# A change to a kernel

A Trainium2 kernel in raw Bass. Each change is traced through the code before it is run; then its result is given, and at the end why.

## The inputs

The reference program's inputs, by name, type and shape:

~~~text
x: float32 [8, 512, 512]
ctx_1024: float32 [8, 77, 512]
cond_1024: float32 [8, 512]
mask_BxS2_bf1: bool [8, 77]
mask_SxS_bk0: bool [512, 512]
L0_xcond_Wq: float32 [512, 512]
L0_xcond_bq: float32 [512]
L0_xcond_Wkv: float32 [512, 1024]
L0_xcond_bkv: float32 [1024]
L0_xcond_Wp: float32 [512, 512]
L0_xcond_bp: float32 [512]
L0_xcond_Wss_q: float32 [512, 1024]
L0_xcond_bss_q: float32 [1024]
L0_xcond_Wss_kv: float32 [512, 1024]
L0_xcond_bss_kv: float32 [1024]
L1_xcond_adaLN_W: float32 [512, 4608]
L1_xcond_adaLN_b: float32 [4608]
L1_xcond_norm1_w: float32 [512]
L1_xcond_qkv_W: float32 [512, 1536]
L1_xcond_attn_out_W: float32 [512, 512]
L1_xcond_normc_w: float32 [512]
L1_xcond_cq_W: float32 [512, 512]
L1_xcond_ck_W: float32 [512, 512]
L1_xcond_cv_W: float32 [512, 512]
L1_xcond_co_W: float32 [512, 512]
L1_xcond_norm2_w: float32 [512]
L1_xcond_mlp_W1: float32 [512, 2048]
L1_xcond_mlp_b1: float32 [2048]
L1_xcond_mlp_W2: float32 [2048, 512]
L1_xcond_mlp_b2: float32 [512]
~~~

## The kernel

This version passes the check below. Parts that the changes do not touch are left out, as marked.

~~~python
from contextlib import ExitStack
import numpy as np
import concourse.bass as bass
from concourse import mybir
F32 = mybir.dt.float32
F32R = mybir.dt.float32r
BF16 = mybir.dt.bfloat16
U8 = mybir.dt.uint8
ALU = mybir.AluOpType
ACT = mybir.ActivationFunctionType
AX_X = mybir.AxisListType.X
P = 128
B = 8
S = 512
D = 512
# ... lines 16 to 18 left out
KC = D // P
TT = S // P
HG = P // HD
NG = NH // HG
GL = HG * L
FF = 4 * D
NF = FF // P
# ... lines 26 to 28 left out
BIG16 = 3.3895313892515355e38
LAG = 3
PR = 8
STEPS = NG * TT
# ... lines 33 to 37 left out
NORM_TURN = 8
class Count:
    def __init__(self, nc, ctx, name, per, unit=1, base=None):
        self.sem = ctx.enter_context(nc.semaphore(name))
        self.per, self.unit, self.base = per, unit, per if base is None else base
# ... lines 43 to 64 left out
def prologue(nc, k):
    with ExitStack() as ctx:
        def sb(name, shape, dt=F32):
            return ctx.enter_context(nc.sbuf_tensor("p_" + name, shape, dt))
        def ps(name):
            return ctx.enter_context(nc.psum_tensor("p_ps_" + name, [P, 512], F32))
        used = []
        def sem(name):
            used.append(ctx.enter_context(nc.semaphore("p_" + name)))
# ... lines 74 to 110 left out
        for w, bias, n, src in (("L0_xcond_Wss_q", "L0_xcond_bss_q", 2, 0), ("L0_xcond_Wss_kv", "L0_xcond_bss_kv", 2, 0),
                                ("L1_xcond_adaLN_W", "L1_xcond_adaLN_b", 9, 1)):
# ... lines 113 to 353 left out
    def __init__(self, nc, ctx, tag):
        def count(name, per, unit=1):
            return Count(nc, ctx, f"{tag}_{name}", per, unit)
        self.x_in = count("x_in", 1, 16)
        self.stats_done = count("stats_done", TT)
        self.mean_var = count("mean_var", TT)
        self.var_eps_done = count("var_eps_done", 1)
        self.rstd_done = count("rstd_done", 1)
        self.normed = count("normed", TT)
        self.mod_done = count("mod_done", 1)
        self.high = count("high", KC)
        self.low = count("low", KC)
def norm_stats(dve, nm, bf, n, tiles=range(TT)):
# ... lines 367 to 372 left out
def norm_rstd(pool, nm, bf, n, neg_half):
    wait_apart(pool, nm.mean_var.sem, nm.mean_var.at(n, TT))
    pool.tensor_scalar(bf["var_eps"][:, :], bf["mv"][:, :, 1], EPS, None, ALU.add).then_inc(nm.var_eps_done.sem, 1)
    pool.wait_ge(nm.var_eps_done.sem, nm.var_eps_done.at(n, 1))
    pool.tensor_tensor(bf["rstd"][:, :], bf["var_eps"][:, :], neg_half[:, :], ALU.pow).then_inc(nm.rstd_done.sem, 1)
def norm_apply(dve, nm, bf, n, tiles=range(TT)):
    dve.wait_ge(nm.rstd_done.sem, nm.rstd_done.at(n, 1))
    for t in tiles:
        dve.tensor_scalar(bf["x"][:, t, :], bf["x"][:, t, :], bf["mv"][:, t, 0:1], bf["rstd"][:, t:t + 1],
                          ALU.subtract, ALU.mult).then_inc(nm.normed.sem, 1)
# ... lines 383 to 385 left out
def mod_copy(dve, nm, bf, mod, b, n, used, used_at):
    dve.wait_ge(used.sem, used_at)
    dve.tensor_copy(bf["mod"][:, :, :, :], mod[:, :, :, bass.ds(b, 1)]).then_inc(nm.mod_done.sem, 1)
def split(dve, nm, n, c, full, high, low):
    dve.tensor_copy(high, full).then_inc(nm.high.sem, 1)
# ... lines 391 to 418 stand in the diff
    def __init__(self, nc, ctx):
        def count(name, per, unit=1):
            return Count(nc, ctx, f"x_{name}", per, unit)
        self.norm = Norm(nc, ctx, "x")
        self.keys_in = count("keys_in", HG, 16)
        self.vals_in = count("vals_in", 1, 16)
        self.gate_in = count("gate_in", 1, 16)
        self.res_in = count("res_in", 1, 16)
        self.dense_mm = count("dense_mm", 8)
        self.dense_out = count("dense_out", 8)
        self.scored = count("scored", 16)
        self.masked = count("masked", 16)
        self.row_max = count("row_max", 16)
        self.shifted = count("shifted", 16)
        self.exped = count("exped", 16)
        self.summed = count("summed", 16)
        self.inverted = count("inverted", 16)
        self.probs = count("probs", 16)
        self.turned = count("turned", 16)
        self.turned_out = count("turned_out", 16)
        self.attended = count("attended", NG)
        self.att_high = count("att_high", NG)
        self.att_low = count("att_low", NG)
        self.projected = count("projected", TT)
        self.gated = count("gated", TT)
        self.added = count("added", TT)
        self.stored = Count(nc, ctx, "x_stored", 1, 16, base=0)
def cross_phase(nc, k, c, layer, src, dst):
    with ExitStack() as ctx:
        def sb(name, shape, dt=F32):
            return ctx.enter_context(nc.sbuf_tensor(f"x{layer}_" + name, shape, dt))
        def ps(name):
            return ctx.enter_context(nc.psum_tensor(f"x{layer}_ps_" + name, [P, 512], F32))
        off = layer * B
        nm = c.norm
        if layer == 0:
            wq, wo, mod, gate_op = "L0_xcond_Wq", "L0_xcond_Wp", k.mod[0], ALU.add
        else:
            wq, wo, mod, gate_op = "L1_xcond_cq_W", "L1_xcond_co_W", k.mod[2], ALU.mult
        bf = norm_buffers(sb)
        wqh, wql = sb("wqh", [P, KC, D], F32R), sb("wql", [P, KC, D], F32R)
        woh, wol = sb("woh", [P, KC, D], F32R), sb("wol", [P, KC, D], F32R)
# ... lines 461 to 467 left out
        probs = sb("probs", [P, STEPS, GL])
# ... lines 469 to 472 left out
        res = sb("res", [P, TT, D])
        bq = sb("bq", [P, KC])
        mask = sb("mask", [P, L])
        if layer == 1:
# ... lines 477 to 492 stand in the diff
                    if before and u % 2 == 0 and 2 <= u <= 2 * TT:
                        project_out(b - 1, u // 2 - 1)
                    if after and n % 2 == 0 and 2 <= n <= 2 * NG:
                        query_out(b + 1, n // 2 - 1, 1 - par)
                    if rest == 1 and g >= 0:
                        attend_out(b, g, par)
                    elif rest == 1 and before:
                        attend_out(b - 1, g + NG, 1 - par)
                    score(b, n, par)
                    if n >= TURN_LAG:
                        turn(b, n - TURN_LAG)
                    elif before:
                        turn(b - 1, n - TURN_LAG + STEPS)
                    if after and n < 2 * NG:
                        query(b + 1, n // 2, n % 2)
                    if rest == 0 and g >= 0:
                        attend(b, g, par)
                    elif rest == 0 and before:
                        attend(b - 1, g + NG, 1 - par)
                    if after2:
                        norm(b + 2, n)
# ... lines 514 to 520 stand in the diff
                query_out(0, m, 0)
            for n in range(STEPS):
                norm(1, n)
# ... lines 524 to 543 left out
        def _(sp):
# ... lines 545 to 548 left out
            def load_x(b):
                wait_apart(sp, c.dense_out.sem, c.dense_out.at(b + off, KC - 8))
                sp.dma_start(bf["x"][:, :, :], row(src, b)).then_inc(nm.x_in.sem, 16)
# ... lines 552 to 558 left out
            def load_vals(b):
                wait_apart(sp, c.attended.sem, c.attended.at(b + off, 0))
                sp.dma_start(vals[:, :], k.vals[layer][bass.ds(b * L, L), :]).then_inc(c.vals_in.sem, 16)
            def load_res(b, first=False):
                if layer == 1:
                    wait_apart(sp, c.gated.sem, c.gated.at(b + off, 0))
                    sp.dma_start(gate[:, :], k.gates[1][bass.ds(b, 1), :].rearrange("o n -> (o n)").partition_broadcast(P)).then_inc(c.gate_in.sem, 16)
                if not (layer == 0 and first):
# ... lines 567 to 573 stand in the diff
            else:
                sp.dma_start(mask_u8[:, :], k.ins["mask_BxS2_bf1"].rearrange("b s -> (b s)").partition_broadcast(P)).then_inc(mask_in, 16)
            sp.wait_ge(keys_zeroed, 2)
            load_keys(0, 0)
            load_vals(0)
# ... lines 579 to 585 stand in the diff
                for i in range(2):
# ... lines 587 to 597 left out
        def _(pool):
# ... lines 599 to 603 left out
            def norm(b, n):
# ... lines 605 to 609 left out
            def score(b, n, par):
# ... lines 611 to 614 left out
            def project_out(b, t):
# ... lines 616 to 618 left out
                pool.tensor_tensor(res[:, t, :], res[:, t, :], gated[:, t % 2, :], ALU.add).then_inc(c.added.sem, 1)
# ... lines 620 to 633 stand in the diff
                n, ch = b + off, step - NORM_TURN - 1
                if 0 <= ch < KC:
# ... lines 636 to 638 left out
                    act.wait_ge(nm.low.sem, nm.low.at(n, ch + 1 - KC))
                    act.activation(full[:, ch, :], dense[ch % 2][:, :], ACT.Identity, bias=bf["mod"][:, 1, ch, :],
                                   scale=bf["mod"][:, 0, ch, :]).then_inc(c.dense_out.sem, 1)
                    act.wait_ge(c.dense_out.sem, c.dense_out.at(n, ch + 1))
                    act.copy(xh[:, ch, :], full[:, ch, :]).then_inc(nm.high.sem, 1)
            def query_out(b, m, par):
# ... lines 645 to 649 left out
            def score(b, n, par):
# ... lines 651 to 654 left out
                act.activation(probs[:, n, :], scores[:, n % 4, :], ACT.Exp, scale=SCALE).then_inc(c.exped.sem, 1)
            def turn(b, h):
# ... lines 657 to 660 left out
                act.copy(probs_t[h // HG % 2][:, h % HG, :], turn_ps[h % 2][0:L, :]).then_inc(c.turned_out.sem, 1)
# ... lines 662 to 668 stand in the diff
                for q in (nm.stats_done, nm.mean_var, nm.normed, nm.mod_done, nm.low, c.row_max, c.shifted, c.summed,
                          c.inverted, c.att_low, c.gated):
# ... lines 671 to 677 stand in the diff
                dve.wait_ge(mask_done, 1)
            def norm(b, step):
                n, ch = b + off, step - NORM_TURN - 2
# ... lines 681 to 718 left out
            def attend_out(b, g, par):
                dve.wait_ge(c.att_high.sem, c.att_high.at(b + off, g + 1))
                dve.tensor_tensor(al[par][:, g, :], att_ps[:, :], ah[par][:, g, :].bitcast(F32), ALU.subtract).then_inc(c.att_low.sem, 1)
            def project_out(b, t):
                n0 = b + off
                if t == 0:
                    dve.wait_ge(c.gate_in.sem, c.gate_in.at(0, 1) if layer == 0 else c.gate_in.at(b + 1, 1))
# ... lines 726 to 738 stand in the diff
                    if ch == 0:
                        pe.wait_ge(nm.normed.sem, nm.normed.at(n, TT))
                    pe.wait_ge(c.dense_out.sem, c.dense_out.at(n, ch - 1))
# ... lines 742 to 744 left out
            def query(b, m, half):
# ... lines 746 to 754 left out
            def score(b, n, par):
# ... lines 756 to 764 left out
            def turn(b, h):
# ... lines 766 to 772 left out
            def attend(b, g, par):
# ... lines 774 to 782 left out
                last.then_inc(c.attended.sem, 1)
# ... lines 784 to 789 stand in the diff
                last = split_matmul(pe, out_ps[:, :], [(ah[par][:, ch, t * P:(t + 1) * P], al[par][:, ch, t * P:(t + 1) * P]) for ch in range(KC)],
# ... lines 791 to 797 stand in the diff
                                            ("value", 2), ("value", 3)] + [("qk", n) for n in range(4, 8)]
DENSE_NOW = {0: [("value", 2, 0)], 1: [("value", 2, 1)], 2: [("value", 3, 0), ("value", 3, 1)],
# ... lines 800 to 805 left out
STATS_AT, APPLY_AT, TURN_AT = (4, 6), (9, 10), (15, 16)
# ... lines 807 to 809 left out
def self_phase(nc, k, src, dst):
    with ExitStack() as ctx:
        def sb(name, shape, dt=F32):
            return ctx.enter_context(nc.sbuf_tensor("s_" + name, shape, dt))
        def ps(name):
            return ctx.enter_context(nc.psum_tensor("s_ps_" + name, [P, 512], F32))
# ... lines 816 to 818 left out
        nm = Norm(nc, ctx, "s")
# ... lines 820 to 829 left out
        attended, att_out = count("attended", 2 * NG), count("att_out", 2 * NG)
        projected, gated_done, added = count("projected", TT), count("gated_done", TT), count("added", TT)
        mask_in, mask_done, rope_in, wo_in = (ctx.enter_context(nc.semaphore("s_" + x)) for x in ("mask_in", "mask_done", "rope_in", "wo_in"))
        bf = norm_buffers(sb)
        res = sb("res", [P, TT, D])
        wh, wl = sb("wh", [P, KC, 3 * D], F32R), sb("wl", [P, KC, 3 * D], F32R)
        wo = sb("wo", [P, KC, D])
# ... lines 837 to 843 left out
        mask_add = sb("mask_add", [P, TT, S], BF16)
        scores = sb("scores", [P, 2, S])
        low_score, sums, inv = sb("low_score", [P, PR]), sb("sums", [P, PR]), sb("inv", [P, PR])
        probs = sb("probs", [P, PR, S])
        probs_t = sb("probs_t", [P, HG, KC, S // 2])
        att = sb("att", [P, NG, S])
        gate, gated = sb("gate", [P, D]), full
# ... lines 851 to 861 stand in the diff
                        dense_out(b, kind, i, par)
            def entry(b, par, before, after):
                for n in range(HS):
                    if before and OUT_AT + 2 <= n <= OUT_AT + 2 * TT and (n - OUT_AT) % 2 == 0:
                        project_out(b - 1, (n - OUT_AT) // 2 - 1)
                    late(b, par, DENSE_NOW, n - 1)
                    if after:
                        late(b + 1, 1 - par, DENSE_NEXT, n - 1)
                        for i, at in enumerate(TURN_AT):
                            if n == at + 1:
                                norm_out(b + 1, (2 * i, 2 * i + 1), b)
                    if n in SPLIT_NOW:
                        qk_split(b, SPLIT_NOW[n])
                    if after and n in SPLIT_NEXT:
                        qk_split(b + 1, SPLIT_NEXT[n])
                    if n % HG == 0 and n >= ATT_LAG + 1:
                        att_out(b, (n - ATT_LAG - 1) // HG, par)
                    elif n % HG == 0 and before:
                        att_out(b - 1, (n - ATT_LAG - 1 + HS) // HG, 1 - par)
                    head(b, n)
                    for kind, i, half in DENSE_NOW.get(n, ()):
                        dense_part(b, kind, i, half)
                    if after:
                        for kind, i, half in DENSE_NEXT.get(n, ()):
                            dense_part(b + 1, kind, i, half)
                        norm(b + 1, n)
                    if before and 0 <= n - OUT_AT < 2 * TT:
                        project(b - 1, (n - OUT_AT) // 2, (n - OUT_AT) % 2)
                    if n % HG == ATT_LAG % HG and n >= ATT_LAG:
                        attend(b, (n - ATT_LAG) // HG, par)
                    elif n % HG == ATT_LAG % HG and before:
                        attend(b - 1, (n - ATT_LAG + HS) // HG, 1 - par)
                    if n >= lag:
                        tail(b, n - lag)
                    elif before:
                        tail(b - 1, n - lag + HS)
# ... lines 898 to 907 stand in the diff
                    if half:
                        dense_out(0, kind, i, 0)
# ... lines 910 to 925 left out
        def nothing(*_):
# ... lines 927 to 929 left out
        def _(sp):
            for q in (nm.x_in, gate_in, res_in, *stack_in):
                sp.sem_inc(q.sem, q.credit)
            def load_x(b):
                wait_apart(sp, act_dense.sem, act_dense.at(b, KC - 8))
                sp.dma_start(bf["x"][:, :, :], row(src, b)).then_inc(nm.x_in.sem, 16)
# ... lines 936 to 949 left out
            def entry(b, first, last):
                if not last:
                    load_x(b + 1)
                for g in range(NG):
# ... lines 954 to 962 stand in the diff
                entry(b, False, False)
            entry(B - 1, False, True)
        @block.gpsimd
        def _(pool):
            for q in (nm.var_eps_done, nm.rstd_done, sin_done, roped, probs_done, added):
                pool.sem_inc(q.sem, q.credit)
            pool.wait_ge(rope_in, 16)
            sin = rope[:, 1, :].unsqueeze(1).broadcast_to([P, 2, S // 2])
            def norm(b, n):
                if n == STATS_AT[-1]:
                    norm_rstd(pool, nm, bf, b, k.neg_half)
            def dense_out(b, kind, i, par):
# ... lines 975 to 983 left out
            def tail(b, s):
                for n in (2 * s, 2 * s + 1):
                    tile = probs[:, n % PR, :]
                    wait_apart(pool, inverted.sem, inverted.at(b, n + 1))
                    pool.tensor_scalar(tile, tile, inv[:, n % PR:n % PR + 1], 0.0, ALU.mult, ALU.add).then_inc(probs_done.sem, 1)
            def project_out(b, t):
# ... lines 990 to 992 left out
                pool.tensor_tensor(res[:, t, :], res[:, t, :], gated[:, t % 2, :], ALU.add).then_inc(added.sem, 1)
# ... lines 994 to 1006 stand in the diff
                    if prev is not None:
                        act.wait_ge(added.sem, added.at(prev, 0))
                for ch in chs:
                    act.wait_ge(dense_mm.sem, dense_mm.at(b, ch + 1))
                    act.wait_ge(nm.low.sem, nm.low.at(b, ch - 1))
                    act.activation(full[:, ch % 2, :], dense[ch % 2][:, :], ACT.Identity, bias=bf["mod"][:, 1, ch, :],
                                   scale=bf["mod"][:, 0, ch, :]).then_inc(act_dense.sem, 1)
                    act.wait_ge(act_dense.sem, act_dense.at(b, ch + 1))
                    act.copy(xh[:, ch, :], full[:, ch % 2, :]).then_inc(nm.high.sem, 1)
            def dense_out(b, kind, t, par):
                if kind == "value":
                    u = DENSE.index((kind, t))
                    act.wait_ge(dense_mm.sem, dense_mm.at(b, u + 1))
                    act.copy(vals[par][:, t, :], dense[u % 2][:, :]).then_inc(act_dense.sem, 1)
            def head(b, s):
                act.wait_ge(turned.sem, turned.at(b, 2 * s - PR + 2))
                for n in (2 * s, 2 * s + 1):
                    act.wait_ge(masked.sem, masked.at(b, n + 1))
                    act.wait_ge(inverted.sem, inverted.at(b, n + 1 - PR))
                    act.activation(probs[:, n % PR, :], scores[:, n % 2, :], ACT.Exp, bias=low_score[:, n % PR:n % PR + 1], scale=-1.0,
                                   accum_out=sums[:, n % PR:n % PR + 1]).then_inc(exped.sem, 1)
            def tail(b, s):
# ... lines 1029 to 1031 left out
                for i in range(2):
                    act.wait_ge(turned.sem, turned.at(b, 2 * s + i + 1))
                    act.copy(probs_t[:, r, 2 * i:2 * i + 2, :], turn_ps[i][:, :].rearrange("p (c n) -> p c n", c=2)).then_inc(turned_out.sem, 1)
            def attended_out(b, slot, par):
# ... lines 1036 to 1052 stand in the diff
                    norm_stats(dve, nm, bf, b, range(0, 2) if n == STATS_AT[0] else range(2, 4))
                if n == STATS_AT[-1]:
                    mod_copy(dve, nm, bf, mod, b, b, act_dense, act_dense.at(b, KC - 8))
                if n in APPLY_AT:
                    norm_apply(dve, nm, bf, b, range(0, 2) if n == APPLY_AT[0] else range(2, 4))
            def norm_out(b, chs, prev):
                for ch in chs:
                    dve.wait_ge(nm.high.sem, nm.high.at(b, ch + 1))
                    dve.tensor_tensor(xl[:, ch, :], full[:, ch % 2, :], xh[:, ch, :].bitcast(F32), ALU.subtract).then_inc(nm.low.sem, 1)
            def dense_out(b, kind, i, par):
# ... lines 1063 to 1070 left out
            def qk_split(b, i):
# ... lines 1072 to 1076 left out
            def head(b, s):
                half = s // HG % 2
                for n in (2 * s, 2 * s + 1):
                    dve.wait_ge(scored.sem, scored.at(b, n + 1))
                    wait_apart(dve, exped.sem, exped.at(b, n - 1))
                    dve.tensor_tensor_reduce(scores[:, n % 2, :], score_ps[n % 2][:, :], mask_add[:, 2 * half + n % 2, :], 1.0, BIG,
                                             ALU.add, ALU.min, low_score[:, n % PR:n % PR + 1]).then_inc(masked.sem, 1)
            def tail(b, s):
                for n in (2 * s, 2 * s + 1):
                    dve.wait_ge(exped.sem, exped.at(b, n + 1))
                    dve.wait_ge(probs_done.sem, probs_done.at(b, n + 1 - PR))
                    dve.reciprocal(inv[:, n % PR:n % PR + 1], sums[:, n % PR:n % PR + 1]).then_inc(inverted.sem, 1)
            def project_out(b, t):
                if t == 0:
                    dve.wait_ge(gate_in.sem, gate_in.at(b, 1))
# ... lines 1092 to 1104 stand in the diff
                    pe.wait_ge(shuffled.sem, shuffled.at(b, i + 1 if u >= 2 else i + 1 - 2 * NG))
                else:
                    pe.wait_ge(act_dense.sem, act_dense.at(b, i + 1 if kind == "norm" else KC + i + 1))
            def norm(b, n):
# ... lines 1109 to 1113 left out
                for ch in (2 * i, 2 * i + 1):
                    dense_free(b, ch)
                    for t in range(TT):
                        last = pe.transpose(dense[ch % 2][:, t * P:(t + 1) * P], bf["x"][:, t, ch * P:(ch + 1) * P], k.ident[:, :])
                    last.then_inc(dense_mm.sem, 1)
            def dense_part(b, kind, i, half):
# ... lines 1120 to 1126 stand in the diff
                    lhs, rhs = [(wh[:, ch, c0:c0 + P], wl[:, ch, c0:c0 + P]) for ch in range(KC)], [(xh[:, ch, :], xl[:, ch, :]) for ch in range(KC)]
                else:
# ... lines 1129 to 1133 left out
            def head(b, s):
# ... lines 1135 to 1143 left out
            def tail(b, s):
# ... lines 1145 to 1152 left out
            def attend(b, slot, par):
# ... lines 1154 to 1157 left out
                pe.wait_ge(att_out.sem, att_out.at(b, slot))
# ... lines 1159 to 1161 left out
                                         probs_t[:, h, ch, :], start=ch == 0, stop=ch == KC - 1)
                last.then_inc(attended.sem, 1)
# ... lines 1164 to 1176 stand in the diff
            return ctx.enter_context(nc.sbuf_tensor("m_" + name, shape, dt))
        def ps(name):
            return ctx.enter_context(nc.psum_tensor("m_ps_" + name, [P, 512], F32))
# ... lines 1180 to 1182 left out
        nm = Norm(nc, ctx, "m")
# ... lines 1184 to 1188 left out
        bf = norm_buffers(sb)
        w1h, w1l = sb("w1h", [P, KC, FF], F32R), sb("w1l", [P, KC, FF], F32R)
        w2h, w2l = sb("w2h", [P, NF, D], F32R), sb("w2l", [P, NF, D], F32R)
# ... lines 1192 to 1195 left out
        gate, gate_bias, b2 = sb("gate", [P, D]), sb("gate_bias", [P, D]), sb("b2", [P, D])
        gated = sb("gated", [P, 2, D])
# ... lines 1198 to 1211 stand in the diff
                    if after and f == 6:
                        norm_in(b + 1)
                    if after and f == 10:
                        norm_t_(b + 1)
                if after:
                    norm_split(b + 1)
                for f in range(NF - mlag, NF):
# ... lines 1219 to 1227 stand in the diff
            pass
        block = ctx.enter_context(nc.Block())
        @block.sync
        def _(sp):
            for q in (nm.x_in, gate_in, res_in):
                sp.sem_inc(q.sem, q.credit)
            def load_x(b):
                wait_apart(sp, full_done.sem, full_done.at(b, 0))
                sp.dma_start(bf["x"][:, :, :], row(src, b)).then_inc(nm.x_in.sem, 16)
            def load_res(b, first=False):
                wait_apart(sp, gated_done.sem, gated_done.at(b, 0))
                sp.dma_start(gate[:, :], k.gates[2][bass.ds(b, 1), :].rearrange("o n -> (o n)").partition_broadcast(P)).then_inc(gate_in.sem, 16)
                if not first:
                    wait_apart(sp, stored.sem, stored.at(b, 0))
                sp.dma_start(res[:, :, :], row(src, b)).then_inc(res_in.sem, 16)
# ... lines 1243 to 1252 stand in the diff
            load_res(B - 1)
        @block.gpsimd
        def _(pool):
            for q in (nm.var_eps_done, nm.rstd_done, added):
                pool.sem_inc(q.sem, q.credit)
            def finish(b):
                pool.wait_ge(res_in.sem, res_in.at(b, 1))
                for t in range(TT):
                    pool.wait_ge(biased.sem, biased.at(b, t + 1))
# ... lines 1262 to 1274 stand in the diff
                act.wait_ge(nm.low.sem, nm.low.at(b, 0))
                for ch in range(KC):
                    act.wait_ge(norm_t.sem, norm_t.at(b, ch + 1))
                    act.activation(full[:, ch, :], norm_ps[ch % 2][:, :], ACT.Identity, bias=bf["mod"][:, 1, ch, :],
                                   scale=bf["mod"][:, 0, ch, :]).then_inc(full_done.sem, 1)
            def up(b, f):
# ... lines 1281 to 1292 stand in the diff
                mod_copy(dve, nm, bf, mod, b, b, full_done, full_done.at(b, 0))
                norm_apply(dve, nm, bf, b)
            def norm_split(b):
# ... lines 1296 to 1299 left out
            def up(b, f):
# ... lines 1301 to 1304 left out
                dve.tensor_tensor(hl[:, f % ring, :], hid[:, f % 2, :], hh[:, f % ring, :].bitcast(F32), ALU.subtract).then_inc(h_low.sem, 1)
            def finish(b):
                dve.wait_ge(gate_in.sem, gate_in.at(b, 1))
                dve.tensor_tensor(gate_bias[:, :], gate[:, :], b2[:, :], ALU.mult).then_inc(bias_done.sem, 1)
                dve.wait_ge(bias_done.sem, bias_done.at(b, 1))
                dve.wait_ge(summed.sem, summed.at(b, NF))
                for t in range(TT):
                    dve.wait_ge(added.sem, added.at(b, t - 1))
# ... lines 1313 to 1319 stand in the diff
                pe.sem_inc(q.sem, q.credit)
            def norm_t_(b):
# ... lines 1322 to 1327 left out
            def up(b, f):
# ... lines 1329 to 1333 left out
            def down(b, f):
                pe.wait_ge(h_low.sem, h_low.at(b, f + 1))
                for t in range(TT):
                    if f == 0:
                        pe.wait_ge(gated_done.sem, gated_done.at(b, t + 1 - TT))
                    for n, (a, c) in enumerate(((hh, w2h), (hh, w2l), (hl, w2h))):
# ... lines 1340 to 1347 stand in the diff
    emb = np.concatenate([freqs, freqs], axis=-1)
    cos, sin = np.cos(emb).astype(np.float32), np.sin(emb).astype(np.float32)
    sign = np.where(np.arange(HD) < HD // 2, np.float32(-1), np.float32(1))
    return np.ascontiguousarray(np.stack([np.tile(cos.T, (HG, 1)), np.tile((sin * sign).T, (HG, 1))]))
def program(nc, ins, rope, out):
    with ExitStack() as ctx:
        PASSED.clear()
        k = Kernel()
        k.ins, k.rope, k.out = ins, rope, out
# ... lines 1357 to 1363 left out
        k.neg_half = ctx.enter_context(nc.sbuf_tensor("neg_half", [P, TT], F32))
        k.mod = [ctx.enter_context(nc.sbuf_tensor(f"mod{n}", [P, 2, KC, B], F32)) for n in range(4)]
# ... lines 1366 to 1377 left out
    arrays, ins = {}, {}
# ... lines 1379 to 1381 left out
        ins[name] = nc.dram_tensor(name, a.shape, mybir.dt.from_np(a.dtype), kind="ExternalInput").ap()
# ... lines 1383 to 1388 left out
~~~

## The check

Each version is built for the chip and then run in the instruction-level simulator with its race detector on. The run must end, and the outputs must be finite and agree with the reference within bounds. A version can fail by a data race, a semaphore race, a deadlock, NaN or inf, wrong values, a read of memory that it has not written, or a refusal by the build. The simulator fills memory that was never written with NaN and refuses most reads of bytes that still belong to an earlier tile.

## Change 1, to the kernel above

~~~diff
--- before.py
+++ after.py
@@ -391,28 +391,31 @@
     dve.wait_ge(nm.high.sem, nm.high.at(n, c + 1))
     dve.tensor_tensor(low, full, high.bitcast(F32), ALU.subtract).then_inc(nm.low.sem, 1)
 class Weights:
-    def __init__(self, nc, ctx, tag, stage):
-        self.stage = stage
-        self.chunk_in = [ctx.enter_context(nc.semaphore(f"{tag}_w_in{n}")) for n in range(4)]
+    def __init__(self, nc, ctx, tag, stage, slots, chunks):
+        self.stage, self.slots, self.chunks = stage, slots, chunks
+        self.chunk_in = [ctx.enter_context(nc.semaphore(f"{tag}_w_in{n}")) for n in range(slots)]
         self.scaled = ctx.enter_context(nc.semaphore(f"{tag}_w_scaled"))
         self.high_done = ctx.enter_context(nc.semaphore(f"{tag}_w_high"))
         self.low_done = ctx.enter_context(nc.semaphore(f"{tag}_w_low"))
-    def load(self, sp, chunks):
-        for n, (src, _, _, _) in enumerate(chunks):
-            if n >= 4:
-                sp.wait_ge(self.low_done, n - 3)
-            sp.dma_start(self.stage[:, n % 4, :], src).then_inc(self.chunk_in[n % 4], 16)
-    def high(self, act, chunks):
-        for n, (_, high, _, scale) in enumerate(chunks):
-            act.wait_ge(self.chunk_in[n % 4], 16 * (n // 4 + 1))
+    def load(self, sp):
+        for n, (src, _, _, _) in enumerate(self.chunks):
+            if n >= self.slots:
+                sp.wait_ge(self.low_done, n - self.slots + 1)
+            sp.dma_start(self.stage[:, n % self.slots, :], src).then_inc(self.chunk_in[n % self.slots], 16)
+    def high(self, act, first, end):
+        for n in range(first, end):
+            _, high, _, scale = self.chunks[n]
+            place = self.stage[:, n % self.slots, :]
+            act.wait_ge(self.chunk_in[n % self.slots], 16 * (n // self.slots + 1))
             if scale != 1.0:
-                act.mul(self.stage[:, n % 4, :], self.stage[:, n % 4, :], scale).then_inc(self.scaled, 1)
-                act.wait_ge(self.scaled, 1 + sum(c[3] != 1.0 for c in chunks[:n]))
-            act.copy(high, self.stage[:, n % 4, :]).then_inc(self.high_done, 1)
-    def low(self, dve, chunks):
-        for n, (_, high, low, _) in enumerate(chunks):
+                act.mul(place, place, scale).then_inc(self.scaled, 1)
+                act.wait_ge(self.scaled, 1 + sum(c[3] != 1.0 for c in self.chunks[:n]))
+            act.copy(high, place).then_inc(self.high_done, 1)
+    def low(self, dve, first, end):
+        for n in range(first, end):
+            _, high, low, _ = self.chunks[n]
             dve.wait_ge(self.high_done, n + 1)
-            dve.tensor_tensor(low, self.stage[:, n % 4, :], high.bitcast(F32), ALU.subtract).then_inc(self.low_done, 1)
+            dve.tensor_tensor(low, self.stage[:, n % self.slots, :], high.bitcast(F32), ALU.subtract).then_inc(self.low_done, 1)
 def weight_chunks(w, cols, high, low, scale=1.0):
     return [(w[c * P:(c + 1) * P, cols], high[:, c, :], low[:, c, :], scale) for c in range(KC)]
 class CrossCounts:
@@ -477,16 +480,17 @@
             mask_u8, ctx_mask = sb("mask_u8", [P, B * L], U8), sb("ctx_mask", [P, B * L])
         dense, score_ps, turn_ps = [ps(f"dense{n}") for n in range(2)], [ps(f"score{n}") for n in range(2)], [ps(f"turn{n}") for n in range(2)]
         att_ps, out_ps = ps("att"), ps("out")
-        wt = Weights(nc, ctx, f"x{layer}", res)
         bq_in, keys_zeroed, mask_done = (ctx.enter_context(nc.semaphore(f"x{layer}_{x}")) for x in ("bq_in", "keys_zeroed", "mask_done"))
         mask_in = bq_in
-        chunks = weight_chunks(k.ins[wq], slice(0, D), wqh, wql) + weight_chunks(k.ins[wo], slice(0, D), woh, wol)
+        stage = probs[:, :, :].rearrange("p n t -> p (n t)")[:, 0:2 * KC * D].rearrange("p (c n) -> p c n", n=D)
+        wt = Weights(nc, ctx, f"x{layer}", stage, 2 * KC, weight_chunks(k.ins[wq], slice(0, D), wqh, wql)
+                     + weight_chunks(k.ins[wo], slice(0, D), woh, wol))
         def heads4(ap):
             return ap.rearrange("p (h t) -> p h t", h=HG)
         def per_head(ap):
             return ap.unsqueeze(2).broadcast_to([P, HG, L])
         block = ctx.enter_context(nc.Block())
-        def schedule(eng, score, turn, query, query_out, attend, attend_out, norm, project, project_out):
+        def schedule(eng, weights, score, turn, query, query_out, attend, attend_out, norm, project, project_out):
             def entry(b, par, before, after, after2):
                 for n in range(STEPS):
                     u, (g, rest) = n - PROJECT_AT, divmod(n - ATTEND_LAG, HG)
@@ -514,7 +518,10 @@
                     if before and 0 <= u < 2 * TT:
                         project(b - 1, u // 2, u % 2, 1 - par)
             for n in range(STEPS):
+                if n == NORM_TURN:
+                    weights(0)
                 norm(0, n)
+            weights(1)
             for m in range(NG):
                 query(0, m, 0)
                 query(0, m, 1)
@@ -567,7 +574,7 @@
                     wait_apart(sp, c.stored.sem, c.stored.at(b + off, 0))
                 sp.dma_start(res[:, :, :], row(src, b)).then_inc(c.res_in.sem, 16)
             load_x(0)
-            wt.load(sp, chunks)
+            wt.load(sp)
             if layer == 0:
                 sp.dma_start(bq[:, :], k.ins["L0_xcond_bq"].rearrange("(c p) -> p c", p=P), allow_slow_non_contiguous=True).then_inc(bq_in, 16)
                 sp.dma_start(gate[:, :], k.ins["L0_xcond_bp"].partition_broadcast(P)).then_inc(c.gate_in.sem, 16)
@@ -579,7 +586,6 @@
             load_x(1)
             load_x(2)
             load_keys(1, 1)
-            sp.wait_ge(wt.low_done, len(chunks))
             load_res(0, first=True)
             load_x(3)
             with sp.Fori(0, (B - 4) // 2) as j:
@@ -620,14 +626,13 @@
                 if t == TT - 1:
                     pool.wait_ge(c.added.sem, c.added.at(b + off, TT))
                     pool.dma_start(row(dst, b), res[:, :, :]).then_inc(c.stored.sem, 16)
-            schedule(pool, score, nothing, nothing, nothing, nothing, nothing, norm, nothing, project_out)
+            schedule(pool, nothing, score, nothing, nothing, nothing, nothing, nothing, norm, nothing, project_out)
             pool.wait_ge(c.stored.sem, c.stored.at(B - 1 + off, 1))
         @block.scalar
         def _(act):
             if layer == 0:
                 for q in (c.dense_out, nm.high, c.exped, c.turned_out, c.att_high):
                     act.sem_inc(q.sem, q.credit)
-            wt.high(act, chunks)
             if layer == 0:
                 act.wait_ge(bq_in, 16)
             def norm(b, step):
@@ -662,7 +667,7 @@
             def attend_out(b, g, par):
                 act.wait_ge(c.attended.sem, c.attended.at(b + off, g + 1))
                 act.copy(ah[par][:, g, :], att_ps[:, :]).then_inc(c.att_high.sem, 1)
-            schedule(act, score, turn, nothing, query_out, nothing, attend_out, norm, nothing, nothing)
+            schedule(act, lambda i: wt.high(act, i * KC, i * KC + KC), score, turn, nothing, query_out, nothing, attend_out, norm, nothing, nothing)
         @block.vector
         def _(dve):
             if layer == 0:
@@ -671,7 +676,6 @@
                     dve.sem_inc(q.sem, q.credit)
             else:
                 dve.sem_inc(c.masked.sem, c.masked.credit)
-            wt.low(dve, chunks)
             if layer == 1:
                 dve.wait_ge(mask_in, 16)
                 dve.tensor_scalar(ctx_mask[:, :], mask_u8[:, :], BIG, -BIG, ALU.mult, ALU.add).then_inc(mask_done, 1)
@@ -726,13 +730,15 @@
                 dve.wait_ge(c.projected.sem, c.projected.at(n0, t + 1))
                 dve.wait_ge(c.added.sem, c.added.at(n0, t - 1))
                 dve.tensor_tensor(gated[:, t % 2, :], out_ps[:, :], gate[:, :], gate_op).then_inc(c.gated.sem, 1)
-            schedule(dve, score, nothing, nothing, nothing, nothing, attend_out, norm, nothing, project_out)
+            schedule(dve, lambda i: wt.low(dve, i * KC, i * KC + KC), score, nothing, nothing, nothing, nothing, attend_out, norm, nothing, project_out)
         @block.tensor
         def _(pe):
             if layer == 0:
                 for q in (c.dense_mm, c.scored, c.turned, c.attended, c.projected):
                     pe.sem_inc(q.sem, q.credit)
-            pe.wait_ge(wt.low_done, len(chunks))
+            def weights_ready(i):
+                if i == 1:
+                    pe.wait_ge(wt.low_done, KC)
             def norm(b, step):
                 n, ch = b + off, step - NORM_TURN
                 if 0 <= ch < KC:
@@ -784,6 +790,7 @@
             def project(b, t, half, par):
                 n0 = b + off
                 if t == 0 and half == 0:
+                    pe.wait_ge(wt.low_done, 2 * KC)
                     pe.wait_ge(c.att_low.sem, c.att_low.at(n0, NG))
                 if half == 0:
                     pe.wait_ge(c.gated.sem, c.gated.at(n0, t))
@@ -791,7 +798,7 @@
                                     [(woh[:, ch, :], wol[:, ch, :]) for ch in range(KC)], half, 2)
                 if half:
                     last.then_inc(c.projected.sem, 1)
-            schedule(pe, score, turn, query, nothing, attend, nothing, norm, project, nothing)
+            schedule(pe, weights_ready, score, turn, query, nothing, attend, nothing, norm, project, nothing)
 HS = NG * 2 * HG
 ROT = [(d + HD // 2) % HD for d in range(HD)]
 DENSE = [("norm", n) for n in range(KC)] + [("qk", 0), ("qk", 1), ("value", 0), ("value", 1), ("qk", 2), ("qk", 3),
@@ -851,11 +858,11 @@
         mask_u8 = gated[:, 0, :].bitcast(U8).rearrange("p (t n) -> p t n", t=TT)
         dense, score_ps, turn_ps = [ps(f"dense{n}") for n in range(2)], [ps(f"score{n}") for n in range(2)], [ps(f"turn{n}") for n in range(2)]
         att_ps, out_ps = ps("att"), ps("out")
-        wt = Weights(nc, ctx, "s", probs)
         w_qkv = k.ins["L1_xcond_qkv_W"]
         chunks = [(w_qkv[c * P:(c + 1) * P, j * D:(j + 1) * D], wh[:, c, j * D:(j + 1) * D], wl[:, c, j * D:(j + 1) * D],
                    -SCALE if j == 0 else 1.0) for j in range(3) for c in range(KC)]
-        def schedule(eng, lag, head, tail, attend, att_out, dense_part, dense_out, norm, norm_out, qk_split, project, project_out):
+        wt = Weights(nc, ctx, "s", probs, PR, chunks)
+        def schedule(eng, weights, lag, head, tail, attend, att_out, dense_part, dense_out, norm, norm_out, qk_split, project, project_out):
             def late(b, par, table, n):
                 for kind, i, half in table.get(n, ()):
                     if half:
@@ -898,10 +905,13 @@
                 if not after:
                     late(b, par, DENSE_NOW, HS - 1)
             for n in range(HS):
+                if n == TURN_AT[0]:
+                    weights(0, 2 * KC)
                 norm(0, n)
                 if n in TURN_AT:
                     i = TURN_AT.index(n)
                     norm_out(0, (2 * i, 2 * i + 1), None)
+            weights(2 * KC, 3 * KC)
             for n in range(HS):
                 for kind, i, half in DENSE_NEXT.get(n, ()):
                     dense_part(0, kind, i, half)
@@ -954,9 +964,9 @@
                     stack(b, g)
                 load_res(b, first)
             load_x(0)
-            wt.load(sp, chunks)
             sp.dma_start(mask_u8[:, :, :], k.ins["mask_SxS_bk0"].rearrange("(t p) n -> p t n", p=P)).then_inc(mask_in, 16)
             sp.dma_start(rope[:, :, :], k.rope.rearrange("o p n -> p o n")).then_inc(rope_in, 16)
+            wt.load(sp)
             sp.dma_start(wo[:, :, :], k.ins["L1_xcond_attn_out_W"].rearrange("(k p) n -> p k n", p=P)).then_inc(wo_in, 16)
             entry(0, True, False)
             with sp.Fori(1, B - 1) as b:
@@ -994,13 +1004,12 @@
                 if t == TT - 1:
                     pool.wait_ge(added.sem, added.at(b, TT))
                     pool.dma_start(row(dst, b), res[:, :, :]).then_inc(stored.sem, 16)
-            schedule(pool, 1, nothing, tail, nothing, nothing, nothing, dense_out, norm, nothing, nothing, nothing, project_out)
+            schedule(pool, nothing, 1, nothing, tail, nothing, nothing, nothing, dense_out, norm, nothing, nothing, nothing, project_out)
             pool.wait_ge(stored.sem, stored.at(B - 1, 1))
         @block.scalar
         def _(act):
             for q in (act_dense, nm.high, exped, turned_out, att_out):
                 act.sem_inc(q.sem, q.credit)
-            wt.high(act, chunks)
             def norm_out(b, chs, prev):
                 if chs[0] == 0:
                     act.wait_ge(nm.mod_done.sem, nm.mod_done.at(b, 1))
@@ -1036,17 +1045,20 @@
                 act.wait_ge(attended.sem, attended.at(b, slot + 1))
                 half = slot % 2 * (S // 2)
                 act.copy(att[:, slot // 2, half:half + S // 2], att_ps[:, 0:S // 2]).then_inc(att_out.sem, 1)
-            schedule(act, LAG, head, tail, nothing, attended_out, nothing, dense_out, nothing, norm_out, nothing, nothing, nothing)
+            schedule(act, lambda a, b: wt.high(act, a, b), LAG, head, tail, nothing, attended_out, nothing, dense_out, nothing, norm_out, nothing, nothing, nothing)
         @block.vector
         def _(dve):
             for q in (nm.stats_done, nm.mean_var, nm.normed, nm.mod_done, nm.low, cos_done, shuffled, qk_high, qk_low,
                       masked, inverted, gated_done):
                 dve.sem_inc(q.sem, q.credit)
-            wt.low(dve, chunks)
-            dve.wait_ge(mask_in, 16)
-            dve.tensor_scalar(mask_add[:, :, :], mask_u8[:, :, :], -BIG16, BIG16, ALU.mult, ALU.add).then_inc(mask_done, 1)
-            dve.wait_ge(mask_done, 1)
-            dve.wait_ge(rope_in, 16)
+            def weights(first, end):
+                if first == 0:
+                    dve.wait_ge(mask_in, 16)
+                    dve.tensor_scalar(mask_add[:, :, :], mask_u8[:, :, :], -BIG16, BIG16, ALU.mult, ALU.add).then_inc(mask_done, 1)
+                wt.low(dve, first, end)
+                if end == len(chunks):
+                    dve.wait_ge(mask_done, 1)
+                    dve.wait_ge(rope_in, 16)
             cos = rope[:, 0, :].unsqueeze(1).broadcast_to([P, 2, S // 2])
             def norm(b, n):
                 if n in STATS_AT:
@@ -1092,13 +1104,11 @@
                 dve.wait_ge(projected.sem, projected.at(b, t + 1))
                 dve.wait_ge(added.sem, added.at(b, t - 1))
                 dve.tensor_tensor(gated[:, t % 2, :], out_ps[:, :], gate[:, :], ALU.mult).then_inc(gated_done.sem, 1)
-            schedule(dve, 1, head, tail, nothing, nothing, nothing, dense_out, norm, norm_out, qk_split, nothing, project_out)
+            schedule(dve, weights, 1, head, tail, nothing, nothing, nothing, dense_out, norm, norm_out, qk_split, nothing, project_out)
         @block.tensor
         def _(pe):
             for q in (dense_mm, scored, turned, attended, projected):
                 pe.sem_inc(q.sem, q.credit)
-            pe.wait_ge(wt.low_done, len(chunks))
-            pe.wait_ge(wo_in, 16)
             def dense_free(b, u):
                 kind, i = DENSE[u - 2]
                 if kind == "qk":
@@ -1120,7 +1130,10 @@
                 u = DENSE.index((kind, i))
                 if half == 0:
                     if u == KC:
+                        pe.wait_ge(wt.low_done, 2 * KC)
                         pe.wait_ge(nm.low.sem, nm.low.at(b, KC))
+                    if kind == "value" and i == 0:
+                        pe.wait_ge(wt.low_done, 3 * KC)
                     dense_free(b, u)
                 if kind == "qk":
                     c0 = i % 2 * D + i // 2 * P
@@ -1164,13 +1177,14 @@
             def project(b, t, half):
                 if half == 0:
                     if t == 0:
+                        pe.wait_ge(wo_in, 16)
                         pe.wait_ge(att_out.sem, att_out.at(b, 2 * NG))
                     pe.wait_ge(gated_done.sem, gated_done.at(b, t))
                 for ch in (2 * half, 2 * half + 1):
                     last = pe.matmul(out_ps[:, :], att[:, ch, t * P:(t + 1) * P], wo[:, ch, :], start=ch == 0, stop=ch == KC - 1)
                 if half:
                     last.then_inc(projected.sem, 1)
-            schedule(pe, LAG, head, tail, attend, nothing, dense_part, nothing, norm, nothing, nothing, project, nothing)
+            schedule(pe, nothing, LAG, head, tail, attend, nothing, dense_part, nothing, norm, nothing, nothing, project, nothing)
 def mlp_phase(nc, k, src, dst):
     with ExitStack() as ctx:
         def sb(name, shape, dt=F32):
@@ -1198,14 +1212,19 @@
         res = sb("res", [P, TT, D])
         b1 = sb("b1", [P, NF])
         hid_ps, norm_ps, out_ps = [ps(f"hid{n}") for n in range(2)], [ps(f"norm{n}") for n in range(2)], [ps(f"out{n}") for n in range(TT)]
-        wt = Weights(nc, ctx, "m", res)
         w1, w2 = k.ins["L1_xcond_mlp_W1"], k.ins["L1_xcond_mlp_W2"]
-        chunks = [(w1[c * P:(c + 1) * P, j * D:(j + 1) * D], w1h[:, c, j * D:(j + 1) * D], w1l[:, c, j * D:(j + 1) * D], 1.0)
-                  for j in range(FF // D) for c in range(KC)]
-        chunks += [(w2[f * P:(f + 1) * P, :], w2h[:, f, :], w2l[:, f, :], 1.0) for f in range(NF)]
-        def schedule(eng, norm_in, norm_t_, norm_split, up, down, finish):
-            def entry(b, after):
+        up_chunks = [(w1[c * P:(c + 1) * P, j * D:(j + 1) * D], w1h[:, c, j * D:(j + 1) * D], w1l[:, c, j * D:(j + 1) * D], 1.0)
+                     for j in range(FF // D) for c in range(KC)]
+        chunks, end_of = up_chunks[:KC], []
+        for f in range(NF):
+            chunks += up_chunks[KC + f:KC + f + 1] + [(w2[f * P:(f + 1) * P, :], w2h[:, f, :], w2l[:, f, :], 1.0)]
+            end_of.append(len(chunks))
+        wt = Weights(nc, ctx, "m", res, TT, chunks)
+        def schedule(eng, weights, norm_in, norm_t_, norm_split, up, down, finish):
+            def entry(b, after, first=False):
                 for f in range(NF):
+                    if first:
+                        weights(end_of[f - 1] if f else KC, end_of[f])
                     up(b, f)
                     if f >= mlag:
                         down(b, f - mlag)
@@ -1219,9 +1238,11 @@
                     down(b, f)
                 finish(b)
             norm_in(0)
+            weights(0, KC)
             norm_t_(0)
             norm_split(0)
-            with eng.Fori(0, B - 1) as b:
+            entry(0, True, True)
+            with eng.Fori(1, B - 1) as b:
                 entry(b, True)
             entry(B - 1, False)
         def nothing(*_):
@@ -1243,10 +1264,10 @@
             load_x(0)
             sp.dma_start(b1[:, :], k.ins["L1_xcond_mlp_b1"].rearrange("(c p) -> p c", p=P), allow_slow_non_contiguous=True).then_inc(b_in, 16)
             sp.dma_start(b2[:, :], k.ins["L1_xcond_mlp_b2"].partition_broadcast(P)).then_inc(b_in, 16)
-            wt.load(sp, chunks)
+            wt.load(sp)
+            load_x(1)
             sp.wait_ge(wt.low_done, len(chunks))
             load_res(0, first=True)
-            load_x(1)
             with sp.Fori(1, B - 1) as b:
                 load_res(b)
                 load_x(b + 1)
@@ -1262,13 +1283,12 @@
                     pool.tensor_tensor(res[:, t, :], res[:, t, :], gated[:, t % 2, :], ALU.add).then_inc(added.sem, 1)
                 pool.wait_ge(added.sem, added.at(b, TT))
                 pool.dma_start(row(dst, b), res[:, :, :]).then_inc(stored.sem, 16)
-            schedule(pool, lambda b: norm_rstd(pool, nm, bf, b, k.neg_half), nothing, nothing, nothing, nothing, finish)
+            schedule(pool, nothing, lambda b: norm_rstd(pool, nm, bf, b, k.neg_half), nothing, nothing, nothing, nothing, finish)
             pool.wait_ge(stored.sem, stored.at(B - 1, 1))
         @block.scalar
         def _(act):
             for q in (full_done, gelu_done):
                 act.sem_inc(q.sem, q.credit)
-            wt.high(act, chunks)
             act.wait_ge(b_in, 32)
             def norm_t_(b):
                 act.wait_ge(nm.mod_done.sem, nm.mod_done.at(b, 1))
@@ -1281,12 +1301,11 @@
                 act.wait_ge(hidden.sem, hidden.at(b, f + 1))
                 act.wait_ge(h_low.sem, h_low.at(b, f - 1))
                 act.activation(hid[:, f % 2, :], hid_ps[f % 2][:, :], ACT.Gelu_apprx_tanh, bias=b1[:, f:f + 1]).then_inc(gelu_done.sem, 1)
-            schedule(act, nothing, norm_t_, nothing, up, nothing, nothing)
+            schedule(act, lambda a, b: wt.high(act, a, b), nothing, norm_t_, nothing, up, nothing, nothing)
         @block.vector
         def _(dve):
             for q in (nm.stats_done, nm.mean_var, nm.normed, nm.mod_done, nm.high, nm.low, h_high, h_low, bias_done, gated_done, biased):
                 dve.sem_inc(q.sem, q.credit)
-            wt.low(dve, chunks)
             dve.wait_ge(b_in, 32)
             def norm_in(b):
                 norm_stats(dve, nm, bf, b)
@@ -1313,7 +1332,7 @@
                     dve.tensor_tensor(gated[:, t % 2, :], out_ps[t][:, :], gate[:, :], ALU.mult).then_inc(gated_done.sem, 1)
                     dve.wait_ge(gated_done.sem, gated_done.at(b, t + 1))
                     dve.tensor_tensor(gated[:, t % 2, :], gated[:, t % 2, :], gate_bias[:, :], ALU.add).then_inc(biased.sem, 1)
-            schedule(dve, norm_in, nothing, norm_split, up, nothing, finish)
+            schedule(dve, lambda a, b: wt.low(dve, a, b), norm_in, nothing, norm_split, up, nothing, finish)
         @block.tensor
         def _(pe):
             for q in (norm_t, hidden, summed):
@@ -1340,8 +1359,9 @@
                         last = pe.matmul(out_ps[t][:, :], a[:, f % ring, t * P:(t + 1) * P], c[:, f, :],
                                          start=f == 0 and n == 0, stop=f == NF - 1 and n == 2)
                 last.then_inc(summed.sem, 1)
-            pe.wait_ge(wt.low_done, len(chunks))
-            schedule(pe, nothing, norm_t_, nothing, up, down, nothing)
+            def weights_ready(first, end):
+                pe.wait_ge(wt.low_done, end if first == 0 else first)
+            schedule(pe, weights_ready, nothing, norm_t_, nothing, up, down, nothing)
 def rope_tables():
     inv_freq = 1.0 / 10000.0 ** (np.arange(0, HD, 2, dtype=np.float32) / HD)
     freqs = np.outer(np.arange(S // 2, dtype=np.float32), inv_freq)
~~~

### Trace

1. Hunks in order.
- `Weights` gains `slots` and `chunks`. `load` waits `low_done` ≥ n - slots + 1, and `high`/`low` take ranges.
- Cross: the stage moves from `res` to a view of `probs`, with 8 slots and 8 chunks. `schedule` gains `weights`, called at n == NORM_TURN and after the first norm loop.
- Cross SP drops its `low_done` wait before `load_res(0)`. ACT and DVE lose their up-front calls. PE waits `low_done` 4 after the norm loop and 8 in `project`.
- Self: 8 slots in `probs`, 12 chunks, `weights(0, 8)` at n == 15, then `weights(8, 12)`. SP loads mask and rope before the weights. The mask conversion on DVE moves into `weights`. PE waits 8, 12 and `wo_in` at first uses.
- MLP: 4 slots in `res`, W1 and W2 chunks interleaved, entry 0 peeled with `weights` per f, and `load_x(1)` placed after `wt.load(sp)` but before the full `low_done` wait.

2. Cross staging: is a slot overwritten while in flight? Slots 0..7 each take one chunk, so `n >= self.slots` never holds and SP never waits. ACT waits `chunk_in[n]` ≥ 16 and DVE waits `high_done` n+1. The view needs 4096 elements of `probs`, which has STEPS * GL; L and HD are in left-out lines, so the fit is not shown.

3. Does Exp overwrite staging that DVE still reads? `act.activation(probs[:, n, :], ...)` runs in `entry(0)`, after `weights(1)` on both engines. The score chain on ACT follows DVE's per-step results, and those come after `wt.low` in DVE's queue, which the Trainium skill's ScalarE/VectorE/GpSimd queue note calls strict FIFO. The exact ACT waits are left out; nothing printed contradicts the order.

4. Cross weight readers. PE takes `low_done` ≥ 4 before `query(0, 0, 0)`, covering wqh/wql chunks 0..3. DVE's low of chunk n followed `high_done`, so the high half is covered as well. `project` takes ≥ 8 before woh/wol. For progress, DVE's call at n = 8 needs only ACT's call at n = 8, and neither sits behind a norm chunk, since those begin at n = 8 on PE, 9 on ACT and 10 on DVE. `res` no longer stages anything, so dropping SP's wait leaves no overlap there.

5. Self staging. Chunks 8..11 reuse slots 0..3: SP waits `low_done` ≥ 1, 2, 3, 4. DVE supplies these in `weights(0, 8)`, which needs only chunks 0..7. Scaled chunks are 0..3, and the wait is 1 + the earlier count, giving 1, 2, 3, 4. No loop forms here. PE's 8 precedes the first "qk" at u == KC, and 12 precedes value 0. `wo_in` is taken at every `project` t == 0, a constant that stays met.

6. The removed block on DVE held the mask conversion. Which bytes does it read? `mask_u8 = gated[:, 0, :].bitcast(U8)`, and `gate, gated = sb("gate", [P, D]), full`. Thus mask_u8 is full[:, 0, :], 512 fp32 = 2048 bytes per partition, which is TT * S = 4 * 512 bytes. The whole of that half is the mask.

7. Who else writes full[:, 0, :]? ACT's `norm_out(0, (0, 1), None)` at n = 15, through `act.activation(full[:, ch % 2, :], dense[ch % 2][:, :], ...)` with ch = 0. Its waits, one by one:
- `nm.mod_done.at(0, 1)`: incremented by `mod_copy` on DVE at n == STATS_AT[-1] = 6.
- `prev` is None, so no `added` wait.
- `dense_mm.at(0, 1)`: PE's transposes of x, which depend on the normalised x that DVE writes at n = 9 and 10.
- `nm.low.at(0, -1)`: below the credit that DVE adds at the top, so it is met from the start.

8. Where is the conversion now? DVE reaches `weights(0, 2 * KC)` at n == TURN_AT[0] = 15, after its steps 6, 9 and 10. Before the change it stood ahead of `schedule`, so `mod_done` implied that the mask had been read. Now all of ACT's waits are met by DVE work older than the conversion.

9. Does ACT's own `weights(0, 8)` supply the order? `wt.high` waits `chunk_in[0..7]` ≥ 16 and `scaled` 1..4, the latter incremented by ACT itself. SP issues those eight loads without any DVE wait. They are issued after the mask DMA. ACT never waits on `mask_in` or `mask_done` here.

10. Hence ACT's write of full[:, 0, :] for ch = 0 has no edge from DVE's `tensor_scalar(mask_add, mask_u8, ...)`. DVE's own `mask_done` wait is only for itself. This pair is unordered on every schedule, though timing may happen to keep them apart.

11. MLP chunk counts: 4, then per f one W1 and one W2 chunk while W1 lasts. end_of = 6, 8, ..., 18 at f = 6, 28 at f = 11, then 29..32. PE at f = 4 waits end_of[3] = 12, which covers W1 chunks 4..7 of the second column block. The last down needs W2 chunk 15, position 32. PE has waited only 31, but `h_low` for f = 15 comes after that low on DVE.

12. Can SP reach `load_x(1)` in time? In entry 0, DVE at f = 6 has done `low` up to 18, then calls `norm_in(1)`, whose `norm_stats` needs x of entry 1. SP is inside `wt.load(sp)`: load 22 waits `low_done` ≥ 19, and `load_x(1)` stands after load 31. DVE gives 19 only at f = 7. The body of `norm_stats` is left out, but a missing `x_in` wait would leave the read unordered with its DMA. With that wait, SP and DVE wait on each other for ever.

13. Weighing. Two faults stand. The mask overlay in the self phase is an access pair without any edge, and is met when norm chunk 0 of the first entry is written. The MLP cycle lies in a later phase of the program, so the run reaches the overlay first. The forecast is that the race detector reports the access to full[:, 0, :] between ACT and DVE; a hang in the MLP is the next likeliest report.

Verdict before the run: it fails with a data race (chance of passing: 3 in 100).

### Result

The version failed with a data race.

~~~text
RaceCondition: Single-core race (core 0)
WRITE(s_full) without proper synchronization with prior op READ(s_full) which is DVE instruction #803, but this WRITE is only synchronized with DVE instructions through #802.
Prior Instruction I-9645 : DVE TensorScalarPtr wait:S[s_mask_in]>=16 out=[dt.bfloat16@s_mask_add_set:[[2048, 128], [1, 2048]]] in=[dt.uint8@s_full_set:[[4096, 128], [1, 2048]], -338953138925153550000000000000000000000, 338953138925153550000000000000000000000] op0=AluOpType.mult reverse0=False op1=AluOpType.add reverse1=False apply_transpose=False is_tensor_scalar_addr=False is_scalar_tensor_tensor=False is_tensor_tensor_scan=False negate_second_output=False  update:S[s_mask_done]++1
Current Instruction I-7535 : ACT Activation wait:S[s_low]>=3 out=[dt.float32@s_full_set:[[1024, 128], [1, 512]]] in=[dt.float32@s_ps_dense0_set:[[512, 128], [1, 512]], dt.float32@s_mod_set+4:[[8, 128], [1, 1]], dt.float32@s_mod_set:[[8, 128], [1, 1]], 0] func=ActivationFunctionType.Identity  update:S[s_act_dense]++1
~~~

## Trying a fix

Steps 7 to 10 found it: I-7535 is ACT's norm chunk 0 write to `s_full`; I-9645 is DVE's mask conversion, instruction #803, while ACT is ordered only through #802. ACT must wait on `mask_done`. Step 12's MLP cycle is mended too, by issuing `load_x(1)` between weight loads.

~~~diff
--- before.py
+++ after.py
@@ -398,6 +398,7 @@
         self.high_done = ctx.enter_context(nc.semaphore(f"{tag}_w_high"))
         self.low_done = ctx.enter_context(nc.semaphore(f"{tag}_w_low"))
-    def load(self, sp):
-        for n, (src, _, _, _) in enumerate(self.chunks):
+    def load(self, sp, first=0, end=None):
+        for n in range(first, len(self.chunks) if end is None else end):
+            src = self.chunks[n][0]
             if n >= self.slots:
                 sp.wait_ge(self.low_done, n - self.slots + 1)
@@ -1016,4 +1017,6 @@
                     if prev is not None:
                         act.wait_ge(added.sem, added.at(prev, 0))
+                    else:
+                        act.wait_ge(mask_done, 1)
                 for ch in chs:
                     act.wait_ge(dense_mm.sem, dense_mm.at(b, ch + 1))
@@ -1265,6 +1268,7 @@
             sp.dma_start(b1[:, :], k.ins["L1_xcond_mlp_b1"].rearrange("(c p) -> p c", p=P), allow_slow_non_contiguous=True).then_inc(b_in, 16)
             sp.dma_start(b2[:, :], k.ins["L1_xcond_mlp_b2"].partition_broadcast(P)).then_inc(b_in, 16)
-            wt.load(sp)
+            wt.load(sp, 0, end_of[5])
             load_x(1)
+            wt.load(sp, end_of[5])
             sp.wait_ge(wt.low_done, len(chunks))
             load_res(0, first=True)
~~~

The `mask_done` wait puts both the conversion and, through `mask_in`, the mask DMA before ACT's first write; DVE reaches that increment without ACT's norm chunk. In the MLP, load 15 needs `low_done` 12, given at f = 3, so `load_x(1)` precedes `norm_in(1)` at f = 6, and its `full_done` wait needs only chunks 0 to 3. Left-out overlays in the later phases remain the risk, a modest one. Chance of passing: 85 in 100.

The patched version passed the check.

The run confirms that the patched program passes, though not on a chip. The added `mask_done` wait cures the race. DVE's conversion could instead go back ahead of `mod_copy`. The MLP hunk, resting on the left-out `norm_stats`, was not tested alone: loads 16 to 31 now follow `load_x(1)`, which could stand anywhere after load 3 and before load 22.

## Why change 1 failed

By the code and the message, a write on one engine must be ordered, by a wait, after another engine's earlier read of those bytes; the Trainium skill's architecture page says that engines run in parallel unless a semaphore orders them. Before change 1, the conversion's place ahead of `mod_copy` gave that order. A chip could have mask bytes overwritten before they are converted; whether timing would hide it is not run.

The trace in hindsight. The forecast was right. Steps 6 to 9 decided it: the overlay, ACT's waits one by one, and the conversion's new place. The message confirms the ACT and DVE pair of step 10. Recounted: self reloads wait 1 to 4; `end_of` gives 18 at f = 6, 28 at f = 11 and 32 at f = 15; load 22 waits 19.

Step 3 rested on left-out ACT waits, step 2 on the unprinted size of `probs`, and step 12 on the left-out body of `norm_stats`. No run showed the MLP cycle of step 12 by itself, since the failing run stopped at the race. The patched version does not have it: `load_x(1)` there follows the first 16 loads, the last of which needs only `low_done` ≥ 12.

To carry over. When a one-time setup read is moved later on its engine, find every buffer aliased to its source and check that the first overwrite on another engine or by a DMA is still ordered after that read, by a wait for the read's own increment or for one that is ordered after it. An older semaphore of the same engine may have carried that order only because of the read's former place.
